# A change to a kernel

A Trainium2 kernel in raw Bass. Each change is traced through the code before it is run; then its result is given, and at the end why.

## The inputs

The reference program's inputs, by name, type and shape:

~~~text
x: float32 [32, 32, 256]
itok_B_0_7: int32 [32]
fside_8xS_0: float32 [8, 32]
itok_B_0_3: int32 [32]
itok_B_1_198: int32 [32]
L0_cond_weights: float32 [8, 32, 32]
L1_cond_weights: float32 [8, 32, 32]
L2_cond_W_base: float32 [256, 256]
L2_cond_Wt: float32 [256, 256]
L2_cond_A: float32 [4, 16, 256]
L2_cond_B_w: float32 [4, 256, 16]
L2_cond_Wp: float32 [256, 256]
L2_cond_scaling: float32 [4]
L3_cond_weights: float32 [200, 32, 32]
~~~

## The kernel

This version passes the check below.

~~~python
import concourse.bass as bass
from concourse import mybir
from contextlib import ExitStack
B, C, T = 32, 32, 256
SUBJECTS, CONDITIONS = 8, 200
EXPERTS, RANK = 4, 16
P = 128
J = P // C
G = B // J
KC = T // P
ER = EXPERTS * RANK
R4 = P // B
C8 = C // R4
SROWS = SUBJECTS * R4
QW = C + R4
SW = 2 * C8 * C + C
HALF = G // 2
CW = 2 + J + C + P + KC * 2 * ER
SPAD = 2 * SROWS
WARM = (7, 0, 2, 0)
def cond_resid(nc, idx_col, idx_row, subj, const, wtp, x, wb, w3, out):
    fp32, fp32r, bf16, i32 = mybir.dt.float32, mybir.dt.float32r, mybir.dt.bfloat16, mybir.dt.int32
    ALU = mybir.AluOpType
    with ExitStack() as ctx:
        def sb(name, shape, dt=fp32):
            return ctx.enter_context(nc.sbuf_tensor(name, shape, dt))
        def sem(name):
            return ctx.enter_context(nc.semaphore(name))
        cond_col = sb("cond_col", [P, 2], i32)
        cond_rows = sb("cond_rows", [P, 1], i32)
        rows_sb = sb("rows_sb", [P, 2 * B], i32)
        subj_sb = sb("subj_sb", [P, SW + P + 1])
        const_sb = sb("const_sb", [P, CW])
        wtp_sb = sb("wtp_sb", [P, 2, KC, T])
        x_sb = sb("x_sb", [P, G, T])
        m_sb = sb("m_sb", [P, KC, T])
        table = subj_sb[:, 0:SW]
        onehot = subj_sb[:, SW:SW + P]
        subject_of = subj_sb[:, SW + P:SW + P + 1]
        expert_of, scale_of = const_sb[:, 0:1], const_sb[:, 1:2]
        quad = const_sb[:, 2:2 + J]
        eye_c = const_sb[:, CW - KC * 2 * ER - P - C:CW - KC * 2 * ER - P]
        eye_p = const_sb[:, CW - KC * 2 * ER - P:CW - KC * 2 * ER]
        ab_sb = const_sb[:, CW - KC * 2 * ER:CW].rearrange("p (c w n) -> p c w n", c=KC, w=2)
        w3_rows = sb("w3_rows", [P, C8 * C])
        l3raw = sb("l3raw", [P, G, C])
        l3 = sb("l3", [P, G, C])
        l10 = sb("l10", [P, G, SW // C * R4])
        qt = sb("qt", [P, G, QW])
        bd = sb("bd", [P, G, P])
        ql3 = sb("ql3", [P, G, C])
        ql3_hi = sb("ql3_hi", [P, G, C], fp32r)
        ql3_lo = sb("ql3_lo", [P, G, C], fp32r)
        quad_r = sb("quad_r", [P, J], fp32r)
        cb = sb("cb", [P, G, P])
        x2t = sb("x2t", [P, G, KC, P])
        x2t_hi = sb("x2t_hi", [P, G, KC, P], fp32r)
        x2t_lo = sb("x2t_lo", [P, G, KC, P], fp32r)
        m_hi = sb("m_hi", [P, KC, T], fp32r)
        m_lo = sb("m_lo", [P, KC, T], fp32r)
        gt = sb("gt", [P, KC, ER])
        h = sb("h", [P, T])
        h_hi = sb("h_hi", [P, T], fp32r)
        h_lo = sb("h_lo", [P, T], fp32r)
        mask = sb("mask", [P, B // 2])
        z = sb("z", [ER, 2, HALF * P])
        z_parts = sb("z_parts", [P, 2, HALF * P], fp32r)
        y = sb("y", [P, G, T])
        warm = sb("warm", [P, P], bf16)
        bank = [ctx.enter_context(nc.psum_tensor(f"bank{i}", [P, 512], fp32)) for i in range(8)]
        sel_ps = [bank[0][:, 0:C8 * C], bank[1][:, 0:SW - C8 * C]]
        qt_ps = [bank[n][:, 320:320 + HALF * QW].rearrange("p (g c) -> p g c", g=HALF) for n in (1, 2)]
        p_ps = [bank[i][:, 0:2 * C].rearrange("p (g d) -> p g d", g=2) for i in (3, 0, 1, 2)]
        a_ps = [bank[i] for i in (6, 7, 0, 3)]
        c_ps = [bank[i][:, :].rearrange("p (j g d) -> p j g d", j=J // 2, g=G) for i in (5, 1)]
        gt_ps = bank[4][:, 0:KC * ER].rearrange("p (k n) -> p k n", k=KC)
        h_ps = bank[5][:, 0:T]
        z_ps = bank[1]
        y_ps = [bank[i] for i in (2, 6, 7, 4, 5, 0, 3)]
        warm_ps = bank[7]
        cond_loaded, rows_loaded, subj_loaded, const_loaded = map(sem, ("cond_l", "rows_l", "subj_l", "const_l"))
        wp_loaded, wt_loaded, wb_loaded, w3_loaded, w3_asked = map(sem, ("wp_l", "wt_l", "wb_l", "w3_l", "w3_asked"))
        x_loaded = [sem(f"x_l{i}") for i in range(2)]
        stored = sem("stored")
        warm_set, subj_padded, quad_r_done = map(sem, ("warm_set", "subj_padded", "quad_r_done"))
        bd_cleared, cond_rows_done = sem("bd_cleared"), sem("cond_rows_done")
        onehot_done, sel_done, l10_done = sem("onehot_done"), sem("sel_done"), sem("l10_done")
        qt_mm, qt_done, l3raw_done, l3_done = sem("qt_mm"), sem("qt_done"), sem("l3raw_done"), sem("l3_done")
        p_mm, bd_act, bd_dve = sem("p_mm"), sem("bd_act"), sem("bd_dve")
        ql3_done, ql3_hi_done, ql3_lo_done = sem("ql3_done"), sem("ql3_hi_done"), sem("ql3_lo_done")
        c_mm, c_done = sem("c_mm"), sem("c_done")
        gt_mm, h_mm, gt_done, h_done, mask_done = map(sem, ("gt_mm", "h_mm", "gt_done", "h_done", "mask_done"))
        m_done, m_hi_done, m_lo_done = sem("m_done"), sem("m_hi_done"), sem("m_lo_done")
        a_mm, x2t_done, x2t_hi_done, x2t_lo_done = map(sem, ("a_mm", "x2t_done", "x2t_hi_done", "x2t_lo_done"))
        h_hi_done, h_lo_done = sem("h_hi_done"), sem("h_lo_done")
        z_mm, z_done, z_hi_done, z_lo_done = map(sem, ("z_mm", "z_done", "z_hi_done", "z_lo_done"))
        y_mm, y_act, y_dve = sem("y_mm"), sem("y_act"), sem("y_dve")
        block = ctx.enter_context(nc.Block())
        @block.sync
        def _(sp):
            sp.dma_start(subj_sb[0:SPAD, :], subj).then_inc(subj_loaded, 16)
            sp.dma_start(cond_col[:, :], idx_col).then_inc(cond_loaded, 16)
            sp.dma_start(wtp_sb[:, 1], wtp[:, 1]).then_inc(wp_loaded, 16)
            sp.dma_start(wtp_sb[:, 0], wtp[:, 0]).then_inc(wt_loaded, 16)
            sp.dma_start(x_sb[:, 0:2], x[:, 0:2]).then_inc(x_loaded[0], 16)
            sp.wait_ge(w3_asked, 1)
            sp.dma_start(x_sb[:, 2:G], x[:, 2:G]).then_inc(x_loaded[1], 16)
            sp.dma_start(m_sb[:, :, :], wb).then_inc(wb_loaded, 16)
            for n in range(G // 2 - 1):
                sp.wait_ge(y_dve, n + 1)
                sp.wait_ge(y_act, n + 1)
                sp.dma_start(out[:, 2 * n:2 * n + 2], y[:, 2 * n:2 * n + 2]).then_inc(stored, 16)
            sp.wait_ge(y_dve, G // 2)
            sp.dma_start(out[:, G - 2], y[:, G - 2]).then_inc(stored, 16)
            sp.wait_ge(y_act, G // 2)
            sp.dma_start(out[:, G - 1], y[:, G - 1]).then_inc(stored, 16)
            sp.wait_ge(stored, 16 * (G // 2 + 1))
        @block.gpsimd
        def _(pool):
            pool.wait_ge(cond_loaded, 16)
            nc.gpsimd.tensor_scalar(cond_rows[:, :], cond_col[:, 0:1], float(R4), cond_col[:, 1:2],
                                    ALU.mult, ALU.add).then_inc(cond_rows_done, 1)
            pool.wait_ge(cond_rows_done, 1)
            pool.indirect_dma_start(w3_rows[:, :], None, w3,
                                    bass.IndirectOffsetOnAxis(ap=cond_rows[:, :], axis=0),
                                    engine_sem=w3_asked).then_inc(w3_loaded, 16)
            pool.wait_ge(h_done, 1)
            pool.wait_ge(h_hi_done, 1)
            nc.gpsimd.tensor_tensor(h_lo[:, :], h[:, :], h_hi[:, :].bitcast(fp32), ALU.subtract).then_inc(h_lo_done, 1)
            pool.wait_ge(wb_loaded, 16)
            pool.wait_ge(const_loaded, 16)
            for k in range(KC):
                diag = m_sb[:, k, k * P:(k + 1) * P]
                nc.gpsimd.tensor_tensor(diag, diag, eye_p, ALU.add).then_inc(m_done, 1)
            pool.wait_ge(m_hi_done, 1)
            nc.gpsimd.tensor_tensor(m_lo[:, :, :], m_sb[:, :, :], m_hi[:, :, :].bitcast(fp32),
                                    ALU.subtract).then_inc(m_lo_done, 1)
        @block.scalar
        def _(act):
            act.dma_start(rows_sb[:, :], idx_row.partition_broadcast(P)).then_inc(rows_loaded, 16)
            act.dma_start(const_sb[:, :], const).then_inc(const_loaded, 16)
            act.wait_ge(const_loaded, 16)
            nc.scalar.copy(quad_r[:, :], quad).then_inc(quad_r_done, 1)
            for n in range(2):
                act.wait_ge(qt_mm, n + 1)
                nc.scalar.copy(qt[:, HALF * n:HALF * (n + 1), :], qt_ps[n]).then_inc(qt_done, 1)
            act.wait_ge(h_mm, 2 * KC)
            nc.scalar.copy(h[:, :], h_ps).then_inc(h_done, 1)
            nc.scalar.copy(h_hi[:, :], h_ps).then_inc(h_hi_done, 1)
            act.wait_ge(ql3_done, 1)
            nc.scalar.copy(ql3_hi[:, :, :], ql3[:, :, :]).then_inc(ql3_hi_done, 1)
            act.wait_ge(bd_cleared, 1)
            for n in range(G // 2):
                act.wait_ge(p_mm, n + 1)
                for j in range(J // 2, J):
                    q = slice(C * j, C * j + C)
                    last = nc.scalar.copy(bd[q, 2 * n:2 * n + 2, q], p_ps[n][q])
                last.then_inc(bd_act, 1)
            act.wait_ge(m_done, KC)
            nc.scalar.copy(m_hi[:, :, :], m_sb[:, :, :]).then_inc(m_hi_done, 1)
            for n in range(2):
                tiles = slice(HALF * n, HALF * (n + 1))
                for i in range(2):
                    act.wait_ge(c_mm, J // 2 * (i + 1))
                    last = nc.scalar.copy(
                        cb[:, tiles, C * J // 2 * i:C * J // 2 * (i + 1)].rearrange("p g (j d) -> p g j d", j=J // 2),
                        c_ps[i][:, :, tiles].rearrange("p j g d -> p g j d"))
                last.then_inc(c_done, 1)
            def high_part(n):
                pair = slice(2 * n, 2 * n + 2)
                act.wait_ge(x2t_done, n + 1)
                nc.scalar.copy(x2t_hi[:, pair], x2t[:, pair]).then_inc(x2t_hi_done, 1)
            high_part(0)
            high_part(1)
            high_part(2)
            act.wait_ge(gt_mm, KC * KC)
            nc.scalar.copy(gt[:, :, :], gt_ps).then_inc(gt_done, 1)
            high_part(3)
            for n in range(2):
                act.wait_ge(z_done, n + 1)
                nc.scalar.copy(z_parts[0:ER, n], z[:, n]).then_inc(z_hi_done, 1)
            for g in range(1, G, 2):
                act.wait_ge(y_mm, g + 1)
                nc.scalar.copy(y[:, g, :], y_ps[g % len(y_ps)][:, 0:T]).then_inc(y_act, 1)
        @block.vector
        def _(dve):
            nc.vector.memset(warm[:, :], 0.0).then_inc(warm_set, 1)
            nc.vector.memset(subj_sb[SPAD:P, :], 0.0).then_inc(subj_padded, 1)
            nc.vector.memset(bd[:, :, :], 0.0).then_inc(bd_cleared, 1)
            dve.wait_ge(rows_loaded, 16)
            dve.wait_ge(subj_loaded, 16)
            pattern = onehot[0:SROWS, :].rearrange("p (b r) -> p b r", r=R4)
            nc.vector.scalar_tensor_tensor(
                out=pattern, in0=rows_sb[0:SROWS, 0:B].unsqueeze(2).broadcast_to([SROWS, B, R4]),
                scalar=subject_of[0:SROWS, :], in1=pattern, op0=ALU.is_equal, op1=ALU.mult).then_inc(onehot_done, 1)
            dve.wait_ge(const_loaded, 16)
            for n in range(2):
                q = slice(ER * n, ER * n + ER)
                nc.vector.tensor_scalar(mask[q, :], rows_sb[q, B + B // 2 * n:B + B // 2 * (n + 1)],
                                        expert_of[q, :], scale_of[q, :],
                                        ALU.is_equal, ALU.mult).then_inc(mask_done, 1)
            blocks = l10[:, :, :].rearrange("p g (a b) -> p a g b", b=R4)
            for n, part in enumerate((slice(0, C8), slice(C8, SW // C))):
                dve.wait_ge(sel_done, n + 1)
                nc.vector.transpose(blocks[:, part],
                                    sel_ps[n].rearrange("p (a g b) -> p a g b", g=G, b=R4)).then_inc(l10_done, 1)
            dve.wait_ge(w3_loaded, 16)
            nc.vector.transpose(l3raw[:, :, :].rearrange("p g (a b) -> p a g b", b=R4),
                                w3_rows[:, :].rearrange("p (a g b) -> p a g b", g=G, b=R4)).then_inc(l3raw_done, 1)
            dve.wait_ge(l3raw_done, 1)
            nc.vector.tensor_tensor(l3[:, :, :], l3raw[:, :, :], eye_c.unsqueeze(1).broadcast_to([P, G, C]),
                                    ALU.add).then_inc(l3_done, 1)
            dve.wait_ge(l3_done, 1)
            dve.wait_ge(qt_done, 2)
            nc.vector.tensor_tensor(ql3[:, :, :], l3[:, :, :], qt[:, :, C:C + 1].broadcast_to([P, G, C]),
                                    ALU.mult).then_inc(ql3_done, 1)
            dve.wait_ge(bd_cleared, 1)
            for n in range(G // 2):
                dve.wait_ge(p_mm, n + 1)
                for j in range(J // 2):
                    q = slice(C * j, C * j + C)
                    last = nc.vector.tensor_copy(bd[q, 2 * n:2 * n + 2, q], p_ps[n][q])
                last.then_inc(bd_dve, 1)
                if n == 1:
                    dve.wait_ge(ql3_hi_done, 1)
                    nc.vector.tensor_tensor(ql3_lo[:, :, :], ql3[:, :, :], ql3_hi[:, :, :].bitcast(fp32),
                                            ALU.subtract).then_inc(ql3_lo_done, 1)
            def add_bias(n):
                dve.wait_ge(a_mm, n + 1)
                dve.wait_ge(c_done, n // 2 + 1)
                pair = slice(2 * n, 2 * n + 2)
                bias = cb[:, pair].unsqueeze(2).broadcast_to([P, 2, KC, P])
                nc.vector.tensor_tensor(x2t[:, pair], a_ps[n][:, :].rearrange("p (g k n) -> p g k n", g=2, k=KC),
                                        bias, ALU.add).then_inc(x2t_done, 1)
            def low_part(n):
                dve.wait_ge(x2t_hi_done, n + 1)
                pair = slice(2 * n, 2 * n + 2)
                nc.vector.tensor_tensor(x2t_lo[:, pair], x2t[:, pair], x2t_hi[:, pair].bitcast(fp32),
                                        ALU.subtract).then_inc(x2t_lo_done, 1)
            add_bias(0)
            add_bias(1)
            low_part(0)
            add_bias(2)
            add_bias(3)
            low_part(1)
            low_part(2)
            low_part(3)
            dve.wait_ge(z_mm, 1)
            dve.wait_ge(mask_done, 2)
            for n in range(2):
                q = slice(ER * n, ER * n + ER)
                nc.vector.tensor_tensor(z[:, n].rearrange("p (b d) -> p b d", d=C),
                                        z_ps[q, :].rearrange("p (b d) -> p b d", d=C),
                                        mask[q, :].unsqueeze(2).broadcast_to([ER, B // 2, C]),
                                        ALU.mult).then_inc(z_done, 1)
            for n in range(2):
                dve.wait_ge(z_hi_done, n + 1)
                nc.vector.tensor_tensor(z_parts[ER:P, n], z[:, n], z_parts[0:ER, n].bitcast(fp32),
                                        ALU.subtract).then_inc(z_lo_done, 1)
            for g in range(0, G, 2):
                dve.wait_ge(y_mm, g + 1)
                nc.vector.tensor_copy(y[:, g, :], y_ps[g % len(y_ps)][:, 0:T]).then_inc(y_dve, 1)
        @block.tensor
        def _(pe):
            mm = nc.tensor.matmul
            def keep_warm(n):
                for _ in range(n):
                    mm(warm_ps[:, :], warm[:, :], warm[:, 0:1].broadcast_to([P, 512]), start=True, stop=True)
            pe.wait_ge(warm_set, 1)
            keep_warm(WARM[0])
            pe.wait_ge(subj_padded, 1)
            pe.wait_ge(onehot_done, 1)
            mm(sel_ps[0], onehot, table[:, 0:C8 * C], start=True, stop=True).then_inc(sel_done, 1)
            mm(sel_ps[1], onehot, table[:, C8 * C:SW], start=True, stop=True).then_inc(sel_done, 1)
            keep_warm(WARM[1])
            pe.wait_ge(const_loaded, 16)
            pe.wait_ge(wp_loaded, 16)
            def adapters_out(c):
                for n in range(2):
                    mm(h_ps[ER * n:ER * n + ER, :], ab_sb[:, c, 1, :], wtp_sb[:, 1, c, :], start=(c == 0),
                       stop=(c == KC - 1), tile_position=(0, ER * n)).then_inc(h_mm, 1)
            adapters_out(0)
            pe.wait_ge(l10_done, 2)
            for g in range(G):
                for j in range(J):
                    q = slice(C * j, C * j + C)
                    last = mm(qt_ps[g // HALF][q, g % HALF, :], l10[q, g, 0:C], l10[q, g, C:C + QW],
                              start=True, stop=True, tile_position=(C * j, C * j))
                if g % HALF == HALF - 1:
                    last.then_inc(qt_mm, 1)
            def adapters_in(k):
                for c in range(KC):
                    mm(gt_ps[:, k, :], wtp_sb[:, 0, c, k * P:(k + 1) * P], ab_sb[:, c, 0, :],
                       start=(c == 0), stop=(c == KC - 1)).then_inc(gt_mm, 1)
            adapters_out(1)
            keep_warm(WARM[2])
            pe.wait_ge(wt_loaded, 16)
            adapters_in(0)
            pe.wait_ge(l3_done, 1)
            for g in range(G):
                if g % HALF == 0:
                    pe.wait_ge(qt_done, g // HALF + 1)
                for j in range(J):
                    q = slice(C * j, C * j + C)
                    last = mm(p_ps[g // 2][q, g % 2, :], qt[q, g, 0:C], l3[q, g, :], start=True, stop=True,
                              tile_position=(C * j, C * j))
                if g % 2 == 1:
                    last.then_inc(p_mm, 1)
            def left_factors(n):
                if n < 2:
                    pe.wait_ge(x_loaded[n], 16)
                pe.wait_ge(bd_act, n + 1)
                pe.wait_ge(bd_dve, n + 1)
                for g in range(2 * n, 2 * n + 2):
                    for k in range(KC):
                        at = ((g % 2) * KC + k) * P
                        last = mm(a_ps[n][:, at:at + P], x_sb[:, g, k * P:(k + 1) * P], bd[:, g, :],
                                  start=True, stop=True)
                last.then_inc(a_mm, 1)
            keep_warm(WARM[3])
            left_factors(0)
            pe.wait_ge(h_hi_done, 1)
            pe.wait_ge(bd_act, 3)
            pe.wait_ge(bd_dve, 3)
            pe.wait_ge(quad_r_done, 1)
            pe.wait_ge(ql3_hi_done, 1)
            pe.wait_ge(ql3_lo_done, 1)
            for j in range(J):
                one = quad_r[:, j:j + 1].broadcast_to([P, P])
                acc = c_ps[j // 2][:, j % 2]
                mm(acc, one, ql3_hi[:, :, :], start=True, stop=False)
                mm(acc, one, ql3_lo[:, :, :], start=False, stop=True).then_inc(c_mm, 1)
            left_factors(1)
            left_factors(2)
            left_factors(3)
            adapters_in(1)
            pe.wait_ge(m_lo_done, 1)
            def through_base(g):
                if g % 2 == 0:
                    pe.wait_ge(x2t_lo_done, g // 2 + 1)
                if g >= len(y_ps):
                    before = g - len(y_ps)
                    pe.wait_ge(y_act if before % 2 else y_dve, before // 2 + 1)
                for k in range(KC):
                    acc = y_ps[g % len(y_ps)][:, 0:T]
                    mm(acc, x2t_hi[:, g, k, :], m_hi[:, k, :], start=(k == 0), stop=False)
                    mm(acc, x2t_hi[:, g, k, :], m_lo[:, k, :], start=False, stop=False)
                    mm(acc, x2t_lo[:, g, k, :], m_hi[:, k, :], start=False, stop=False)
            def through_adapter(g):
                n, at = g // HALF, g % HALF * P
                if g % HALF == 0:
                    pe.wait_ge(z_hi_done, n + 1)
                    pe.wait_ge(z_lo_done, n + 1)
                acc = y_ps[g % len(y_ps)][:, 0:T]
                mm(acc, z_parts[:, n, at:at + P], h_lo[:, :], start=False, stop=False)
                mm(acc, z_parts[:, n, at:at + P], h_hi[:, :], start=False, stop=True).then_inc(y_mm, 1)
            def adapter_products():
                pe.wait_ge(c_done, 2)
                pe.wait_ge(gt_done, 1)
                pe.wait_ge(x2t_done, G // 2)
                for k in range(KC):
                    for n in range(2):
                        last = mm(z_ps[ER * n:ER * n + ER, :], gt[:, k, :], x2t[:, HALF * n:HALF * (n + 1), k, :],
                                  start=(k == 0), stop=(k == KC - 1), tile_position=(0, ER * n))
                last.then_inc(z_mm, 1)
            for g in range(2):
                through_base(g)
            adapter_products()
            for g in range(2, 6):
                through_base(g)
            pe.wait_ge(h_lo_done, 1)
            for g in range(6):
                through_adapter(g)
            for g in range(6, G):
                through_base(g)
                through_adapter(g)
def kernel(**inputs):
    import numpy as _np
    import concourse.bacc as _bacc
    from concourse import mybir as _mybir
    from concourse.bass_utils import run_bass_kernel_spmd as _run
    a = {k: _np.asarray(v) for k, v in inputs.items()}
    f32 = a["x"].dtype
    w0 = a["L0_cond_weights"].reshape(SUBJECTS, C8, R4, C).transpose(0, 2, 1, 3).reshape(SROWS, C8 * C)
    w1 = a["L1_cond_weights"].reshape(SUBJECTS, C, C8, R4).transpose(0, 3, 2, 1).reshape(SROWS, C8 * C)
    bias = _np.repeat(a["fside_8xS_0"], R4, axis=0)
    eye = _np.eye(C, dtype=f32).reshape(C8, R4, C).transpose(1, 0, 2).reshape(R4, C8 * C)
    table = _np.concatenate([_np.concatenate([w1, w0, bias], 1),
                             _np.concatenate([eye, eye, _np.zeros((R4, C), f32)], 1)], 0)
    table = _np.concatenate([table, _np.zeros((SPAD - len(table), SW), f32)], 0)
    pattern = _np.tile(_np.eye(R4, dtype=f32), (SPAD // R4, B))
    pattern[SROWS + R4:] = 0
    part = _np.arange(P)
    scale = _np.tile(_np.repeat(a["L2_cond_scaling"], RANK), P // ER)[:, None]
    subject = (part[:SPAD] // R4)[:, None].astype(f32)
    const = _np.concatenate([(part % ER // RANK)[:, None].astype(f32), scale,
                             _np.repeat(_np.eye(J, dtype=f32), C, axis=0),
                             _np.tile(_np.eye(C, dtype=f32), (J, 1)), _np.eye(P, dtype=f32)], 1)
    def by_partition(m):
        return m.reshape(KC, P, -1).transpose(1, 0, 2)
    ab = _np.stack([by_partition(a["L2_cond_A"].reshape(ER, T).T),
                    by_partition(a["L2_cond_B_w"].transpose(1, 0, 2).reshape(T, ER))], 2)
    def jg(idx):
        return idx.reshape(G, J).T.reshape(B)
    cond = jg(a["itok_B_1_198"])
    arrays = {
        "idx_col": _np.stack([_np.repeat(cond, R4), (part % R4).astype(cond.dtype)], 1),
        "idx_row": _np.concatenate([jg(a["itok_B_0_7"]), a["itok_B_0_3"]]),
        "subj": _np.concatenate([table, pattern, subject], 1),
        "const": _np.concatenate([const, ab.reshape(P, -1)], 1),
        "wtp": _np.stack([by_partition(a["L2_cond_Wt"]), by_partition(a["L2_cond_Wp"].T)], 1),
        "x": a["x"].reshape(G, J, C, T).transpose(1, 2, 0, 3).reshape(P, G, T),
        "wb": by_partition(a["L2_cond_W_base"].T),
        "w3": a["L3_cond_weights"].transpose(0, 2, 1).reshape(CONDITIONS, C8, R4, C)
              .transpose(0, 2, 1, 3).reshape(CONDITIONS * R4, C8 * C),
    }
    arrays = {f"in_{k}": _np.ascontiguousarray(v) for k, v in arrays.items()}
    nc = _bacc.Bacc("TRN2", target_bir_lowering=False, num_devices=1)
    args = [nc.dram_tensor(k, v.shape, _mybir.dt.from_np(v.dtype), kind="ExternalInput").ap()
            for k, v in arrays.items()]
    out = nc.dram_tensor("out_y", (P, G, T), _mybir.dt.from_np(f32), kind="ExternalOutput").ap()
    cond_resid(nc, *args, out)
    r = _run(nc, [arrays], core_ids=[0])
    y = r.results[0]["out_y"]
    return y.reshape(J, C, G, T).transpose(2, 0, 1, 3).reshape(B, C, T)
~~~

## The check

Each version is built for the chip and then run in the instruction-level simulator with its race detector on. The run must end, and the outputs must be finite and agree with the reference within bounds. A version can fail by a data race, a semaphore race, a deadlock, NaN or inf, wrong values, a read of memory that it has not written, or a refusal by the build. The simulator fills memory that was never written with NaN and refuses most reads of bytes that still belong to an earlier tile. The race detector takes semaphore waits and drains, with what follows from them, as order. Queue order serves between TensorE's matmuls and transposes, except in the row-tile case below; on another engine it does not order a compute instruction's write after an earlier compute instruction's read, whatever the distance. It also counts as data races, when nothing orders them, two engines on one PSUM bank and 32-partition quadrant, reads included; two matmuls from different row tiles of one tiling mode into one bank and quadrant; and two Pool instructions in which different Q7 cores both read or both write the same 16 partitions, the cores being counted from each operand's start partition. A wait on an engine's compute instruction covers its earlier compute instructions. Most reads of SBUF or PSUM bytes last written under another tensor's name are refused, padding included.

## Change 1, to the kernel above

~~~diff
--- before.py
+++ after.py
@@ -15,8 +15,9 @@
 QW = C + R4
 SW = 2 * C8 * C + C
 HALF = G // 2
-CW = 2 + J + C + P + KC * 2 * ER
+CW = 2 + J // 2 + C + P + KC * 2 * ER
 SPAD = 2 * SROWS
+AHEAD = 6
 WARM = (7, 0, 2, 0)
 def cond_resid(nc, idx_col, idx_row, subj, const, wtp, x, wb, w3, out):
     fp32, fp32r, bf16, i32 = mybir.dt.float32, mybir.dt.float32r, mybir.dt.bfloat16, mybir.dt.int32
@@ -38,7 +39,7 @@
         onehot = subj_sb[:, SW:SW + P]
         subject_of = subj_sb[:, SW + P:SW + P + 1]
         expert_of, scale_of = const_sb[:, 0:1], const_sb[:, 1:2]
-        quad = const_sb[:, 2:2 + J]
+        quad = const_sb[:, 2:2 + J // 2]
         eye_c = const_sb[:, CW - KC * 2 * ER - P - C:CW - KC * 2 * ER - P]
         eye_p = const_sb[:, CW - KC * 2 * ER - P:CW - KC * 2 * ER]
         ab_sb = const_sb[:, CW - KC * 2 * ER:CW].rearrange("p (c w n) -> p c w n", c=KC, w=2)
@@ -49,9 +50,8 @@
         qt = sb("qt", [P, G, QW])
         bd = sb("bd", [P, G, P])
         ql3 = sb("ql3", [P, G, C])
-        ql3_hi = sb("ql3_hi", [P, G, C], fp32r)
-        ql3_lo = sb("ql3_lo", [P, G, C], fp32r)
-        quad_r = sb("quad_r", [P, J], fp32r)
+        ql3_parts = sb("ql3_parts", [P, 2, G, C], fp32r)
+        quad_r = sb("quad_r", [P, J // 2], fp32r)
         cb = sb("cb", [P, G, P])
         x2t = sb("x2t", [P, G, KC, P])
         x2t_hi = sb("x2t_hi", [P, G, KC, P], fp32r)
@@ -124,9 +124,6 @@
             pool.indirect_dma_start(w3_rows[:, :], None, w3,
                                     bass.IndirectOffsetOnAxis(ap=cond_rows[:, :], axis=0),
                                     engine_sem=w3_asked).then_inc(w3_loaded, 16)
-            pool.wait_ge(h_done, 1)
-            pool.wait_ge(h_hi_done, 1)
-            nc.gpsimd.tensor_tensor(h_lo[:, :], h[:, :], h_hi[:, :].bitcast(fp32), ALU.subtract).then_inc(h_lo_done, 1)
             pool.wait_ge(wb_loaded, 16)
             pool.wait_ge(const_loaded, 16)
             for k in range(KC):
@@ -135,6 +132,9 @@
             pool.wait_ge(m_hi_done, 1)
             nc.gpsimd.tensor_tensor(m_lo[:, :, :], m_sb[:, :, :], m_hi[:, :, :].bitcast(fp32),
                                     ALU.subtract).then_inc(m_lo_done, 1)
+            pool.wait_ge(h_done, 1)
+            pool.wait_ge(h_hi_done, 1)
+            nc.gpsimd.tensor_tensor(h_lo[:, :], h[:, :], h_hi[:, :].bitcast(fp32), ALU.subtract).then_inc(h_lo_done, 1)
         @block.scalar
         def _(act):
             act.dma_start(rows_sb[:, :], idx_row.partition_broadcast(P)).then_inc(rows_loaded, 16)
@@ -146,9 +146,10 @@
                 nc.scalar.copy(qt[:, HALF * n:HALF * (n + 1), :], qt_ps[n]).then_inc(qt_done, 1)
             act.wait_ge(h_mm, 2 * KC)
             nc.scalar.copy(h[:, :], h_ps).then_inc(h_done, 1)
-            nc.scalar.copy(h_hi[:, :], h_ps).then_inc(h_hi_done, 1)
             act.wait_ge(ql3_done, 1)
-            nc.scalar.copy(ql3_hi[:, :, :], ql3[:, :, :]).then_inc(ql3_hi_done, 1)
+            for n in range(2):
+                q = slice(P // 2 * n, P // 2 * (n + 1))
+                nc.scalar.copy(ql3_parts[q, n], ql3[q]).then_inc(ql3_hi_done, 1)
             act.wait_ge(bd_cleared, 1)
             for n in range(G // 2):
                 act.wait_ge(p_mm, n + 1)
@@ -156,8 +157,7 @@
                     q = slice(C * j, C * j + C)
                     last = nc.scalar.copy(bd[q, 2 * n:2 * n + 2, q], p_ps[n][q])
                 last.then_inc(bd_act, 1)
-            act.wait_ge(m_done, KC)
-            nc.scalar.copy(m_hi[:, :, :], m_sb[:, :, :]).then_inc(m_hi_done, 1)
+            nc.scalar.copy(h_hi[:, :], h_ps).then_inc(h_hi_done, 1)
             for n in range(2):
                 tiles = slice(HALF * n, HALF * (n + 1))
                 for i in range(2):
@@ -170,6 +170,8 @@
                 pair = slice(2 * n, 2 * n + 2)
                 act.wait_ge(x2t_done, n + 1)
                 nc.scalar.copy(x2t_hi[:, pair], x2t[:, pair]).then_inc(x2t_hi_done, 1)
+            act.wait_ge(m_done, KC)
+            nc.scalar.copy(m_hi[:, :, :], m_sb[:, :, :]).then_inc(m_hi_done, 1)
             high_part(0)
             high_part(1)
             high_part(2)
@@ -214,6 +216,12 @@
             dve.wait_ge(qt_done, 2)
             nc.vector.tensor_tensor(ql3[:, :, :], l3[:, :, :], qt[:, :, C:C + 1].broadcast_to([P, G, C]),
                                     ALU.mult).then_inc(ql3_done, 1)
+            def bias_low_part(n):
+                q, other = slice(P // 2 * n, P // 2 * (n + 1)), slice(P // 2 * (1 - n), P // 2 * (2 - n))
+                dve.wait_ge(ql3_hi_done, n + 1)
+                nc.vector.tensor_tensor(ql3_parts[other, n], ql3[q], ql3_parts[q, n].bitcast(fp32),
+                                        ALU.subtract).then_inc(ql3_lo_done, 1)
+            bias_low_part(0)
             dve.wait_ge(bd_cleared, 1)
             for n in range(G // 2):
                 dve.wait_ge(p_mm, n + 1)
@@ -222,9 +230,7 @@
                     last = nc.vector.tensor_copy(bd[q, 2 * n:2 * n + 2, q], p_ps[n][q])
                 last.then_inc(bd_dve, 1)
                 if n == 1:
-                    dve.wait_ge(ql3_hi_done, 1)
-                    nc.vector.tensor_tensor(ql3_lo[:, :, :], ql3[:, :, :], ql3_hi[:, :, :].bitcast(fp32),
-                                            ALU.subtract).then_inc(ql3_lo_done, 1)
+                    bias_low_part(1)
             def add_bias(n):
                 dve.wait_ge(a_mm, n + 1)
                 dve.wait_ge(c_done, n // 2 + 1)
@@ -323,13 +329,11 @@
             pe.wait_ge(bd_act, 3)
             pe.wait_ge(bd_dve, 3)
             pe.wait_ge(quad_r_done, 1)
-            pe.wait_ge(ql3_hi_done, 1)
-            pe.wait_ge(ql3_lo_done, 1)
             for j in range(J):
-                one = quad_r[:, j:j + 1].broadcast_to([P, P])
-                acc = c_ps[j // 2][:, j % 2]
-                mm(acc, one, ql3_hi[:, :, :], start=True, stop=False)
-                mm(acc, one, ql3_lo[:, :, :], start=False, stop=True).then_inc(c_mm, 1)
+                pe.wait_ge(ql3_hi_done, j // 2 + 1)
+                pe.wait_ge(ql3_lo_done, j // 2 + 1)
+                mm(c_ps[j // 2][:, j % 2], quad_r[:, j % 2:j % 2 + 1].broadcast_to([P, P]), ql3_parts[:, j // 2],
+                   start=True, stop=True).then_inc(c_mm, 1)
             left_factors(1)
             left_factors(2)
             left_factors(3)
@@ -363,16 +367,18 @@
                         last = mm(z_ps[ER * n:ER * n + ER, :], gt[:, k, :], x2t[:, HALF * n:HALF * (n + 1), k, :],
                                   start=(k == 0), stop=(k == KC - 1), tile_position=(0, ER * n))
                 last.then_inc(z_mm, 1)
-            for g in range(2):
-                through_base(g)
+            through_base(0)
+            through_base(1)
             adapter_products()
-            for g in range(2, 6):
+            for g in range(2, AHEAD):
                 through_base(g)
             pe.wait_ge(h_lo_done, 1)
-            for g in range(6):
+            for g in range(HALF):
                 through_adapter(g)
-            for g in range(6, G):
+            for g in range(AHEAD, G):
                 through_base(g)
+                through_adapter(g - AHEAD + HALF)
+            for g in range(G - AHEAD + HALF, G):
                 through_adapter(g)
 def kernel(**inputs):
     import numpy as _np
@@ -394,7 +400,7 @@
     scale = _np.tile(_np.repeat(a["L2_cond_scaling"], RANK), P // ER)[:, None]
     subject = (part[:SPAD] // R4)[:, None].astype(f32)
     const = _np.concatenate([(part % ER // RANK)[:, None].astype(f32), scale,
-                             _np.repeat(_np.eye(J, dtype=f32), C, axis=0),
+                             _np.tile(_np.repeat(_np.eye(J // 2, dtype=f32), C, axis=0), (2, 1)),
                              _np.tile(_np.eye(C, dtype=f32), (J, 1)), _np.eye(P, dtype=f32)], 1)
     def by_partition(m):
         return m.reshape(KC, P, -1).transpose(1, 0, 2)
~~~

### Trace

**Step 1. The hunks, in order.**
- Constants: `CW` uses `J // 2`, giving 2+2+32+128+256 = 420. `AHEAD = 6` is new.
- `quad` narrows to `const_sb[:, 2:4]`.
- `ql3_hi`/`ql3_lo` become `ql3_parts` [P, 2, 8, 32] fp32r, and `quad_r` is [P, 2].
- Pool: the `h_lo` subtract moves behind `m_lo`.
- ACT: the `h_hi` copy (bank 5) moves behind the `bd` copies. The single `ql3_hi` copy becomes two half-partition copies, so `ql3_hi_done` reaches 2.
- ACT: the `m_hi` copy moves behind the `cb` copies.
- DVE: `bias_low_part(n)` is called before the `bd` loop and at n == 1, so `ql3_lo_done` reaches 2.
- PE: one matmul per j replaces two, with waits inside the loop (banks 5 and 1).
- PE: the order of `through_base`/`through_adapter` changes.
- Host: the quad columns in `const` change.

**Step 2. Does the constant layout still agree?** The host array has 1+1 columns, then a [64, 2] block tiled to [128, 2], then 32, 128 and 2·2·64 = 256, for 420 in all. `eye_c` starts at 420-256-128-32 = 4, right after `quad` at 2:4. `eye_p` starts at 36 and `ab_sb` at 164. The widths match `CW`.

**Step 3. Is `ql3_parts` fully written before it is read?**
- n=0: ACT writes partitions 0:64 of part 0 from `ql3[0:64]`. DVE writes `other` = slice(64, 128) of part 0 with the low parts of `ql3[0:64]`.
- n=1: ACT writes 64:128 of part 1. DVE writes `other` = slice(0, 64) of part 1.

All 128 partitions of both parts have a writer, and no two writes share bytes. PE at j=0,1 waits for `ql3_hi_done` ≥ 1 and `ql3_lo_done` ≥ 1, and at j=2,3 for ≥ 2 of each. Each semaphore is incremented by one engine only, in sequence, so value 1 means part 0 and value 2 means both.

**Step 4. Is the sum right?** Column 0 of `quad_r` is one on partitions 0-31 and 64-95. Column 1 is one on 32-63 and 96-127. For j=0, part 0 gives the high values of `ql3[0:32]` plus the low values of the same rows, held at 64-95. For j=1, rows 32-63 plus lows at 96-127. For j=2, column 0 on part 1 picks highs at 64-95 and their lows at 0-31. For j=3, column 1 picks highs at 96-127 and lows at 32-63. That is the earlier two-matmul sum, in one contraction.

**Step 5. Are the new operands legal?** The low-part subtract has both SBUF inputs starting at the same partition (0 or 64), so it is not the two-quadrant form that the Trainium skill warns of under VectorE. Its output starts at the other half. The existing line `nc.vector.tensor_tensor(z_parts[ER:P, n], z[:, n], z_parts[0:ER, n].bitcast(fp32)` has that same shape. The matmul takes fp32r on both sides, and both writers store into an fp32r tensor. The moving size is 8·32 = 256 columns, and the output is half of a 512-column bank.

**Step 6. Does `start=True` at j=1 spoil j=0?** Both outputs lie in bank 5. The skill's PSUM page says that the flag clears written bits over the bank, not data. The j=0 group is already complete and never adds again, so its data stay. The same holds for j=2 and j=3 in bank 1.

**Step 7. DVE's read of `ql3`, its own output.** ACT waits on `ql3_done` before the first half copy, and DVE waits on `ql3_hi_done` ≥ 1. This chain orders the write of `ql3` before the subtract. Part 1 uses value 2, which also covers ACT's second copy.

**Step 8. Can the early `bias_low_part(0)` deadlock?** DVE waits on ACT, which has to pass `qt_mm` 1 and 2, then `h_mm` ≥ 4. PE issues `adapters_out(1)` after the qt matmuls, which need `l10_done` ≥ 2, already issued by DVE. None of this needs the later `bd` copies. No cycle forms here.

**Step 9. Bank 5: the moved `h_hi` copy against the c matmuls.** `h_ps` and `c_ps[0]` share bank 5. PE still has `pe.wait_ge(h_hi_done, 1)` before the c loop. In between, PE writes banks 3, 0, 1, 2 (`p_ps`) and bank 6 (`left_factors(0)`), while DVE reads only the `p_ps` banks. The h matmuls are covered by `act.wait_ge(h_mm, 2 * KC)`. ACT reaches `h_hi` after `p_mm` ≥ 4, and PE issues all p matmuls before that wait. Both conflict and cycle are closed.

**Step 10. Bank 1: the c matmuls against `p_ps[2]`.** `bd_act` ≥ 3 and `bd_dve` ≥ 3 are still waited for, covering both readers. The qt read from bank 1 is covered by `qt_done`, waited for earlier on PE. `quad_r_done` stays as well.

**Step 11. The moved `m_hi`, `m_lo` and `h_lo`.** Pool now waits `wb_loaded` and `const_loaded` and adds the two diagonals, reaching `m_done` = 2. ACT waits for 2 after the `cb` copies, which need c_mm 2 and 4. PE can provide those without m. Then `m_hi_done` lets `m_lo` run, and `h_lo` follows with its own waits `h_done` and `h_hi_done`. PE holds `m_lo_done` before base 0 and `h_lo_done` before adapter 0. ACT's `high_part(0)` only starts later, and nothing before `m_hi` needs it. `m_hi` reads DMA bytes through Pool's `wb_loaded` wait, carried by `m_done`.

**Step 12. The new y order.** Bases 0-5 run, with z products after base 1. Adapters 0-3 follow, then base 6, adapter 6-6+4 = 4, base 7, adapter 5, and finally `range(6, 8)` gives adapters 6 and 7. Every base precedes its adapter, and `y_mm` counts 1..8 in g order, as the copies' `g + 1` expects.

**Step 13. Do seven banks suffice?** `y_ps` maps g=0..7 to 2,6,7,4,5,0,3,2. Base 7 reuses bank 2: before = 0, so PE waits for `y_dve` ≥ 1. DVE's copy of g=0 needs `y_mm` ≥ 1, from adapter 0, already issued. Open groups then sit in banks 5 (adapter 4 issued), 0, 3 and 2, so no start flag clears an open group. Base 6 in bank 3 replaces `a_ps[3]`, whose read is covered by `x2t_done` ≥ 4. Bases 4 and 5 use banks 5 and 0, covered by `c_done` 2 and `x2t_done` 4. Base 3 in bank 4 is behind `gt_done`.

**Step 14. z parts and stores.** Adapter 4 waits for `z_hi_done` and `z_lo_done` ≥ 2, and adapter 0 for ≥ 1. ACT performs both z copies before its y copies, and DVE both subtracts before its own, so neither waits on a later y. The output DMAs wait on unchanged counts 1..4.

**Step 15. Weighing.** No fault was found. The riskiest accesses are the delayed `h_hi` read of bank 5, closed by `pe.wait_ge(h_hi_done, 1)`, and base 7's reuse of bank 2, closed by the `y_dve` wait. The split bias sum is ordered by `pe.wait_ge(ql3_lo_done, j // 2 + 1)` and matches the tiled quad columns. The forecast is that this version passes.

Verdict before the run: it passes the check (chance of passing: 94 in 100).

### Result

The version passed the check.

## Why change 1 passed

A near version failed with a data race:

~~~text
RaceCondition: Serialization hazard (Pool instruction with Q7 core 0 reading SBUF partitions 64-79 then Pool instruction with Q7 core 4 reading SBUF partitions 64-79): the earlier instruction is Pool instruction #9 and engine Pool is only synchronized with Pool instructions through #7 when the current instruction issues; two Q7 cores both reading, or both writing, the same 16 SBUF partitions at the same time can corrupt data and hang the Pool engine (seen on trn2 hardware). Make the Pool engine wait for the earlier instruction's completion before it issues the current one.
Earlier instruction:
[cut]
~~~

From that version to this one:

~~~diff
--- before.py
+++ after.py
@@ -125,9 +125,4 @@
                                     bass.IndirectOffsetOnAxis(ap=cond_rows[:, :], axis=0),
                                     engine_sem=w3_asked).then_inc(w3_loaded, 16)
-            for n in range(2):
-                q, other = slice(P // 2 * n, P // 2 * (n + 1)), slice(P // 2 * (1 - n), P // 2 * (2 - n))
-                pool.wait_ge(ql3_hi_done, n + 1)
-                nc.gpsimd.tensor_tensor(ql3_parts[other, n], ql3[q], ql3_parts[q, n].bitcast(fp32),
-                                        ALU.subtract).then_inc(ql3_lo_done, 1)
             pool.wait_ge(wb_loaded, 16)
             pool.wait_ge(const_loaded, 16)
@@ -222,4 +217,10 @@
             nc.vector.tensor_tensor(ql3[:, :, :], l3[:, :, :], qt[:, :, C:C + 1].broadcast_to([P, G, C]),
                                     ALU.mult).then_inc(ql3_done, 1)
+            def bias_low_part(n):
+                q, other = slice(P // 2 * n, P // 2 * (n + 1)), slice(P // 2 * (1 - n), P // 2 * (2 - n))
+                dve.wait_ge(ql3_hi_done, n + 1)
+                nc.vector.tensor_tensor(ql3_parts[other, n], ql3[q], ql3_parts[q, n].bitcast(fp32),
+                                        ALU.subtract).then_inc(ql3_lo_done, 1)
+            bias_low_part(0)
             dve.wait_ge(bd_cleared, 1)
             for n in range(G // 2):
@@ -229,4 +230,6 @@
                     last = nc.vector.tensor_copy(bd[q, 2 * n:2 * n + 2, q], p_ps[n][q])
                 last.then_inc(bd_dve, 1)
+                if n == 1:
+                    bias_low_part(1)
             def add_bias(n):
                 dve.wait_ge(a_mm, n + 1)
~~~

The split of `ql3` into 64-partition halves is where this could most easily break, because the engine running the subtracts matters. The near version ran them on Pool. Its n=1 subtract reads `ql3[q]` and `ql3_parts[q, n]` from partition 64, so its Q7 core 0 reads 64-79. The next Pool compute instruction is the add on `diag` and `eye_p`, which start at partition 0, so its core 4 reads 64-79. The message names core 0 then core 4 on exactly those partitions. That #9 is the n=1 subtract and the later one the first diagonal add is likely, since the message is cut. `pool.wait_ge(wb_loaded, 16)` and `pool.wait_ge(const_loaded, 16)` are DMA waits and do not cover #9.

The rule comes from the message: two cores both reading, or both writing, the same 16 partitions need Pool to wait for the earlier instruction's completion (an explicit drain serves too).

Here `nc.vector.tensor_tensor(ql3_parts[other, n], ql3[q], ...)` does the work on DVE. Every remaining Pool compute operand starts at partition 0, so each core keeps its own partitions. DVE takes its order from `dve.wait_ge(ql3_hi_done, n + 1)`, both inputs share a start partition, and PE waits on `ql3_lo_done` at `j // 2 + 1`. How this version behaves on a chip: not run.

The trace in hindsight. The forecast was right. Steps 3, 5 and 7 decided it: full coverage of `ql3_parts`, legal DVE inputs and the `ql3_hi_done` chain. The trace never compared start partitions between Pool instructions, though step 11 followed Pool's moved work; that is the risk the near version shows.

Step 9 is false in "In between, PE writes banks 3, 0, 1, 2 (`p_ps`) and bank 6": counted from the h matmuls, `keep_warm(WARM[2])` also writes bank 7 and `adapters_in(0)` bank 4. Neither is bank 5.

Step 13 is false in "Open groups then sit in banks 5 (adapter 4 issued), 0, 3 and 2": adapter 4 closed bank 5 with `stop=True`, so the open banks are 0, 3 and 2.

The pass settles the bank 5 and bank 2 doubts in the simulator only.

To carry over. When work is split into partition halves, check which engine runs each half: a Pool instruction that reads from partition 64 on, beside one that reads from 0 and reaches past 63, puts different Q7 cores on the same 16 partitions, and the later one needs the earlier one's completion first, by a Pool wait or an explicit drain.
